# A change to a kernel

A Trainium2 kernel in Tile for eight cores. Each change is traced through the code before it is run; then its result is given, and at the end why.

## The inputs

From the reference program:

~~~python
kernel_name = 'mk_flamingo_gated_d1_seqx_r8_3b777a'
~~~

The reference program's inputs, by name, type and shape, before any split over the cores:

~~~text
x: bfloat16 [4, 256, 128]
ctx_2048: bfloat16 [4, 256, 256]
mask_BxS2_fk1: bfloat16 [4, 256]
g_xattn: bfloat16 [1]
g_ffn: bfloat16 [1]
L0_xattn_W_src: bfloat16 [256, 256]
L0_xattn_b_src: bfloat16 [256]
L0_xattn_W_tgt: bfloat16 [128, 128]
L0_xattn_b_tgt: bfloat16 [128]
L0_xattn_W_out: bfloat16 [128, 256]
L0_xattn_b_out: bfloat16 [128]
L0_ffn_router_w: bfloat16 [128, 8]
L0_ffn_router_b: bfloat16 [8]
L0_ffn_w1: bfloat16 [8, 128, 1024]
L0_ffn_b1: bfloat16 [8, 1024]
L0_ffn_w2: bfloat16 [8, 512, 128]
L0_ffn_b2: bfloat16 [8, 128]
~~~

## The kernel

This version passes the check below.

~~~python
from concourse import bass, mybir
BF = mybir.dt.bfloat16
F32 = mybir.dt.float32
I32 = mybir.dt.int32
U32 = mybir.dt.uint32
ALU = mybir.AluOpType
ACT = mybir.ActivationFunctionType
AX = mybir.AxisListType
def input_shard_spec():
    b = ("core_a", "core_b")
    return {
        "x": (b, "hbm", None),
        "ctx_2048": (b, None, None),
        "mask_BxS2_fk1": (b, None),
    }
def kernel(tc, ins, outs):
    nc = tc.nc
    out = outs[0]
    x, ctx, mask = ins["x"], ins["ctx_2048"], ins["mask_BxS2_fk1"]
    g_x, g_f = ins["g_xattn"], ins["g_ffn"]
    W_src, b_src = ins["L0_xattn_W_src"], ins["L0_xattn_b_src"]
    W_tgt, b_tgt = ins["L0_xattn_W_tgt"], ins["L0_xattn_b_tgt"]
    W_out, b_out = ins["L0_xattn_W_out"], ins["L0_xattn_b_out"]
    r_w, r_b = ins["L0_ffn_router_w"], ins["L0_ffn_router_b"]
    w1, b1 = ins["L0_ffn_w1"], ins["L0_ffn_b1"]
    w2, b2 = ins["L0_ffn_w2"], ins["L0_ffn_b2"]
    P = 128
    V, S, G, T = nc.vector, nc.scalar, nc.gpsimd, nc.tensor
    with tc.sbuf_pool(name="sb", bufs=1) as sb, tc.psum_pool(name="ps", bufs=7) as psp, tc.psum_pool(name="psw", bufs=1) as pswp, tc.manual_schedule():
        def bank(dt=F32):
            n = 512 if dt == F32 else 1024
            return psp.tile([P, n], dt, name="bank_bf" if dt == BF else "bank", tag="bank")
        def st(shape, dt, name):
            return sb.tile(shape, dt, name=name)
        def mm(out, lhsT, rhs, start, stop):
            T.matmul(out, lhsT=lhsT, rhs=rhs, start=start, stop=stop, skip_group_check=True)
        x_sb = st([P, P], BF, "x_sb")
        ctx_sb = st([P, 2, 256], BF, "ctx_sb")
        wsrc_sb = st([P, 2, 256], BF, "wsrc_sb")
        wtgt_sb = st([P, P], BF, "wtgt_sb")
        wout_sb = st([P, 256], BF, "wout_sb")
        mbc = st([P, 256], BF, "mbc")
        tmbc = st([P, P], BF, "tmbc")
        gg = st([P, 2], BF, "gg")
        bsrc = st([1, 256], BF, "bsrc")
        btgt = st([1, P], BF, "btgt")
        bout = st([1, P], BF, "bout")
        rb = st([P, 8], BF, "rb")
        rw = st([P, 8], BF, "rw")
        b1_sb = st([8, 1024], BF, "b1_sb")
        b2_sb = st([8, P], BF, "b2_sb")
        w1_sb = st([P, 8, 1024], BF, "w1_sb")
        w2_sb = st([P, 4, 8, P], BF, "w2_sb")
        ones = st([P, 512], BF, "ones")
        mones = st([P, P], BF, "mones")
        rones = st([P, P], BF, "rones")
        ident = st([P, P], BF, "ident")
        ident2 = st([P, P, 2], BF, "ident2")
        dsel = st([P, 8, P], BF, "dsel")
        pm = st([P, 2], F32, "pm")
        pmi = st([P, 2], I32, "pmi")
        iota8 = st([P, 8], F32, "iota8")
        epst = st([P, 1], F32, "epst")
        mone1 = st([P, 2], F32, "mone1")
        vaug = st([P, 2, 8, 17], BF, "vaug")
        nc.scalar.preload_act_table_set("natural_log_exp_and_others")
        nc.sync.dma_start(out=x_sb[:], in_=x[0, :, :])
        nc.scalar.dma_start(out=ctx_sb[:], in_=ctx[0, :, :].rearrange("(c p) f -> p c f", p=P))
        nc.sync.dma_start(out=wsrc_sb[:], in_=W_src[:, :].rearrange("(c p) f -> p c f", p=P))
        nc.scalar.dma_start(out=wtgt_sb[:], in_=W_tgt[:, :])
        pid = nc.sync.partition_id()
        nc.scalar.dma_start(out=wout_sb[:], in_=W_out[:, :])
        nc.sync.dma_start(out=tmbc[:], in_=mask[0, bass.ds((pid % 2) * P, P)].partition_broadcast(P))
        nc.sync.dma_start(out=gg[:, 0:1], in_=g_x[:].partition_broadcast(P))
        nc.sync.dma_start(out=gg[:, 1:2], in_=g_f[:].partition_broadcast(P))
        for e in range(0, 8, 2):
            nc.sync.dma_start(out=w1_sb[:, e : e + 2, :], in_=w1[e : e + 2, :, :].rearrange("e d f -> d e f"))
        for c in range(4):
            nc.sync.dma_start(out=w2_sb[:, c, :, :], in_=w2[:, c * P : (c + 1) * P, :].rearrange("e p d -> p e d"))
        G.dma_start(out=mbc[:], in_=mask[0, :].partition_broadcast(P))
        G.memset(ident[:], 1.0)
        G.affine_select(out=ident[:], in_=ident[:], pattern=[[-1, P]], compare_op=ALU.is_equal, fill=0.0, base=0, channel_multiplier=1)
        G.iota(pmi[:], pattern=[[0, 2]], base=0, channel_multiplier=1)
        G.dma_start(out=btgt[:], in_=b_tgt[:].unsqueeze(0))
        G.dma_start(out=bsrc[:], in_=b_src[:].unsqueeze(0))
        G.dma_start(out=bout[:], in_=b_out[:].unsqueeze(0))
        G.dma_start(out=rw[:], in_=r_w[:, :])
        G.dma_start(out=rb[:], in_=r_b[:].partition_broadcast(P))
        G.dma_start(out=b1_sb[:], in_=b1[:, :])
        G.dma_start(out=b2_sb[:], in_=b2[:, :])
        G.tensor_copy(ident2[:], ident[:].unsqueeze(2).to_broadcast([P, P, 2]))
        V.memset(ones[:], 1.0)
        V.memset(epst[:], 1e-5)
        V.memset(mone1[:], -1.0)
        V.memset(mones[:], -1.0)
        V.memset(rones[:], 1.0 / P)
        V.memset(vaug[:, :, :, 16:17], 1.0)
        V.tensor_scalar(out=pmi[:], in0=pmi[:], scalar1=16, scalar2=None, op0=ALU.bitwise_and)
        V.tensor_scalar(out=pm[:, 1:2], in0=pmi[:, 1:2], scalar1=1.0 / 64.0, scalar2=None, op0=ALU.mult)
        V.tensor_scalar(out=pm[:, 0:1], in0=pm[:, 1:2], scalar1=-1.0, scalar2=0.25, op0=ALU.mult, op1=ALU.add)
        warm = pswp.tile([P, 512], F32, name="warm")
        def fill(k, n=256):
            for _ in range(k):
                mm(warm[:, 0:n], ones[:, 0:P], ones[:, 0:n], True, True)
        def rstd_of(mv, nm):
            ln = st([P, 1], F32, nm + "_ln")
            rs = st([P, 1], F32, nm + "_rs")
            S.activation(ln[:], mv[:, 1:2], ACT.Ln, bias=epst[:])
            S.activation(rs[:], ln[:], ACT.Exp, scale=-0.5)
            return rs
        ctxT = st([P, 2, 256], BF, "ctxT")
        wkT = st([P, 2, P], BF, "wkT")
        wvT = st([P, 2, P], BF, "wvT")
        wqT = st([P, P], BF, "wqT")
        woT = st([P, 2, P], BF, "woT")
        xnT = st([P, P], BF, "xnT")
        mb = st([P, 256], BF, "mb")
        tmx = st([P, 2, P], BF, "tmx")
        kT = st([P, 256], BF, "kT")
        qx = st([P, 2, P], BF, "qx")
        xn = st([P, P], BF, "xn")
        bs1 = st([P, 6], F32, "bs1")
        mv1 = st([P, 2], F32, "mv1")
        fill(5, 512)
        V.bn_stats(bs1[:], x_sb[:])
        V.bn_aggr(mv1[:], bs1[:])
        rs1 = rstd_of(mv1, "ln1")
        ptA = bank(BF)
        for fc in range(2):
            for c in range(2):
                T.transpose(ptA[:, fc * 256 + c * P : fc * 256 + (c + 1) * P], ctx_sb[:, c, fc * P : (fc + 1) * P], ident[:])
        S.copy(ctxT[:, 0, :], ptA[:, 0:256])
        ptB = bank(BF)
        for fc in range(2):
            T.transpose(ptB[:, fc * P : (fc + 1) * P], wsrc_sb[:, 0, fc * P : (fc + 1) * P], ident[:])
        S.copy(wkT[:].rearrange("p a b -> p (a b)"), ptB[:, 0:256])
        T.transpose(ptB[:, 256 : 256 + P], wtgt_sb[:], ident[:])
        S.copy(wqT[:], ptB[:, 256 : 256 + P])
        V.tensor_scalar(out=xn[:], in0=x_sb[:], scalar1=mv1[:, 0:1], scalar2=rs1[:], op0=ALU.subtract, op1=ALU.mult)
        V.tensor_copy(ctxT[:, 1, :], ptA[:, 256:512])
        T.transpose(ptB[:, 256 + P : 512], xn[:], ident[:])
        V.tensor_copy(xnT[:], ptB[:, 256 + P : 512])
        V.tensor_scalar(out=mb[:], in0=mbc[:], scalar1=0.0, scalar2=-1e30, op0=ALU.is_equal, op1=ALU.mult)
        for i in range(2):
            V.tensor_scalar(out=tmx[:, i, :], in0=tmbc[:], scalar1=pm[:, i : i + 1], scalar2=None, op0=ALU.mult)
        pkq = bank()
        pk, pq = pkq[:, 0:256], pkq[:, 256 : 256 + P]
        mm(pq, btgt[:], ones[0:1, 0:P], True, False)
        mm(pk, bsrc[:, 0:P], ones[0:1, 0:256], False, False)
        for fc in range(2):
            mm(pk, wkT[:, fc, :], ctxT[:, fc, :], False, fc == 1)
        mm(pq, wqT[:], xnT[:], False, True)
        V.tensor_tensor(out=kT[:], in0=pk, in1=mbc[:], op=ALU.mult)
        V.tensor_tensor(out=qx[:], in0=pq.unsqueeze(1).to_broadcast([P, 2, P]), in1=tmx[:], op=ALU.mult)
        mx = st([P, 8], BF, "mx")
        R = st([P, 4, P, 2], BF, "R")
        at = st([P, 4, 2, 2, P], BF, "at")
        v1s = []
        for j in range(4):
            ps1 = bank()
            v1s.append(ps1[:].rearrange("p (i s) -> p i s", i=2))
            mm(v1s[j], ones[32 * j : 32 * j + 1, 0:P], mb[32 * j : 32 * j + 1, :].unsqueeze(1).to_broadcast([1, 2, 256]), True, False)
        for j in range(4):
            qd = slice(32 * j, 32 * j + 32)
            for i in range(2):
                mm(v1s[j][:, i, :], qx[qd, i, :], kT[qd, :], False, True)
        eg = st([P, 2], F32, "eg")
        tg = st([P, 2], F32, "tg")
        tgh = st([P, 1], F32, "tgh")
        G.tensor_scalar(out=eg[:], in0=gg[:], scalar1=40.0, scalar2=2.0, op0=ALU.min, op1=ALU.mult)
        S.activation(eg[:], eg[:], ACT.Exp)
        G.tensor_scalar(out=eg[:], in0=eg[:], scalar1=1.0, scalar2=None, op0=ALU.add)
        G.tensor_tensor(out=tg[:], in0=eg[:], in1=mone1[:], op=ALU.pow)
        G.tensor_scalar(out=tg[:], in0=tg[:], scalar1=-2.0, scalar2=1.0, op0=ALU.mult, op1=ALU.add)
        def make_R(j):
            (V if j >= 2 else G).tensor_tensor(
                out=R[:, j, :, :], in0=ident2[:], in1=mx[:, 2 * j : 2 * j + 2].unsqueeze(1).to_broadcast([P, P, 2]), op=ALU.mult
            )
        for j in range(4):
            V.tensor_reduce(out=mx[:, 2 * j : 2 * j + 2], in_=v1s[j], axis=AX.X, op=ALU.max)
            make_R(j)
        G.iota(iota8[:], pattern=[[1, 8]], base=0, channel_multiplier=0, allow_small_or_imprecise_dtypes=True)
        G.tensor_scalar(out=tgh[:], in0=tg[:, 1:2], scalar1=0.5, scalar2=None, op0=ALU.mult)
        G.iota(dsel[:], pattern=[[1, 8], [0, P]], base=0, channel_multiplier=0, allow_small_or_imprecise_dtypes=True)
        G.affine_select(out=dsel[:], in_=dsel[:], pattern=[[0, 8], [-1, P]], compare_op=ALU.is_equal, fill=-1.0, base=0, channel_multiplier=1)
        ptC = bank(BF)
        for fc in range(2):
            T.transpose(ptC[:, fc * P : (fc + 1) * P], wsrc_sb[:, 1, fc * P : (fc + 1) * P], ident[:])
        S.copy(wvT[:].rearrange("p a b -> p (a b)"), ptC[:, 0:256])
        for fc in range(2):
            T.transpose(ptC[:, 256 + fc * P : 256 + (fc + 1) * P], wout_sb[:, fc * P : (fc + 1) * P], ident[:])
        pv = bank()
        for c in range(2):
            mm(pv[:, 256 + c : 257 + c], mbc[0:1, c * P : (c + 1) * P], ones[0:1, 0:1], c == 0, True)
        mm(pv[:, 264:272], rones[:], rw[:], False, True)
        for c in range(2):
            mm(pv[:, c * P : (c + 1) * P], ones[0:1, 0:P], bsrc[:, P:256], False, False)
        mcol = st([P, 2], F32, "mcol")
        S.copy(mcol[:], pv[:, 256:258])
        fill(1, 512)
        for c in range(2):
            for fc in range(2):
                mm(pv[:, c * P : (c + 1) * P], ctxT[:, fc, c * P : (c + 1) * P], wvT[:, fc, :], False, fc == 1)
        for c in range(2):
            S.activation(vaug[:, c, :, 0:16], pv[:, c * P : (c + 1) * P].rearrange("p (h d) -> p h d", d=16), ACT.Copy, scale=mcol[:, c : c + 1])
        S.activation(woT[:].rearrange("p a b -> p (a b)"), ptC[:, 256:512], ACT.Copy, scale=tg[:, 0:1])
        boutg = st([1, P], BF, "boutg")
        S.activation(boutg[:], bout[:], ACT.Copy, scale=tg[0:1, 0:1])
        rwc = st([P, 8], F32, "rwc")
        V.tensor_tensor(out=rwc[:], in0=rw[:], in1=pv[:, 264:272], op=ALU.subtract)
        def scoresT(j):
            qd = slice(32 * j, 32 * j + 32)
            ps2 = bank()
            v2 = ps2[:].rearrange("p (c n) -> p c n", c=2)
            for c in range(2):
                mm(v2[:, c, :], mb[32 * j : 32 * j + 1, c * P : (c + 1) * P], ones[32 * j : 32 * j + 1, 0:256], c == 0, False)
            for c in range(2):
                mm(v2[:, c, :], kT[qd, c * P : (c + 1) * P], qx[qd, :, :].rearrange("p i t -> p (i t)"), False, False)
            return ps2
        def sub_exp(j, ps2):
            v2 = ps2[:].rearrange("p (c n) -> p c n", c=2)
            for c in range(2):
                mm(v2[:, c, :].rearrange("p (i t) -> p i t", i=2), mones[:], R[:, j, :, :].rearrange("p t i -> p i t"), False, True)
            S.activation(at[:, j, :, :, :].rearrange("p c i t -> p (c i t)"), ps2[:], ACT.Exp)
        def attnv(j):
            for i in range(2):
                for c in range(2):
                    mm(av[:, 2 * j + i, :], at[:, j, c, i, :], vaug[:, c, 2 * j + i, :], j == 0 and i == 0 and c == 0, c == 1)
        p2 = [scoresT(0), scoresT(1)]
        fill(2)
        sub_exp(0, p2[0])
        p2.append(scoresT(2))
        sub_exp(1, p2[1])
        p2.append(scoresT(3))
        pav = bank()
        av = pav[:, 0:136].rearrange("p (h d) -> p h d", d=17)
        sub_exp(2, p2[2])
        attnv(0)
        sub_exp(3, p2[3])
        attnv(1)
        px2 = bank()
        px2T = bank()
        mm(px2T[:, 0:P], x_sb[:], ident[:], True, False)
        mm(px2T[:, 0:P], boutg[:], ones[0:1, 0:P], False, False)
        mm(px2T[:, 0:P], woT[:, 0, :], xnT[:], False, False)
        mm(px2[:, 0:P], ident[:], x_sb[:], True, False)
        mm(px2[:, 0:P], ones[0:1, 0:P], boutg[:], False, False)
        mm(px2[:, 0:P], xnT[:], woT[:, 0, :], False, False)
        attnv(2)
        fill(1)
        attnv(3)
        fill(4)
        rc = st([P, 8], F32, "rc")
        V.reciprocal(rc[:].unsqueeze(2), av[:, :, 16:17])
        upd = st([P, 8, 16], BF, "upd")
        V.tensor_tensor(out=upd[:], in0=av[:, :, 0:16], in1=rc[:].unsqueeze(2).to_broadcast([P, 8, 16]), op=ALU.mult)
        pu = bank(BF)
        T.transpose(pu[:, 0:P], upd[:].rearrange("p h d -> p (h d)"), ident[:])
        fill(2)
        updT = st([P, P], BF, "updT")
        V.tensor_copy(updT[:], pu[:, 0:P])
        mm(px2T[:, 0:P], woT[:, 1, :], updT[:], False, True)
        mm(px2[:, 0:P], updT[:], woT[:, 1, :], False, True)
        x2T = st([P, P], F32, "x2T")
        S.copy(x2T[:], px2T[:, 0:P])
        x2 = st([P, P], F32, "x2")
        S.copy(x2[:], px2[:, 0:P])
        bs2 = st([P, 6], F32, "bs2")
        mv2 = st([P, 2], F32, "mv2")
        V.bn_stats(bs2[:], px2[:, 0:P])
        V.bn_aggr(mv2[:], bs2[:])
        rs2 = rstd_of(mv2, "ln2")
        fill(4)
        pl = bank()
        mm(pl[:, 0:8], x2T[:], rwc[:], True, True)
        x2n = st([P, P], BF, "x2n")
        G.tensor_scalar(out=x2n[:], in0=x2[:], scalar1=mv2[:, 0:1], scalar2=rs2[:], op0=ALU.subtract, op1=ALU.mult)
        nc.scalar.preload_act_table_set("exp_and_others")
        lg = st([P, 8], F32, "lg")
        V.scalar_tensor_tensor(out=lg[:], in0=pl[:, 0:8], scalar=rs2[:], in1=rb[:], op0=ALU.mult, op1=ALU.add)
        m8 = st([P, 8], F32, "m8")
        i8 = st([P, 8], U32, "i8")
        V.max(m8[:], lg[:])
        V.max_index(i8[:], m8[:], lg[:])
        D = st([P, 8, P], BF, "D")
        for q in range(2):
            V.tensor_scalar(out=D[:, 4 * q : 4 * q + 4, :], in0=dsel[:, 4 * q : 4 * q + 4, :], scalar1=i8[:, 0:1], scalar2=None, op0=ALU.is_equal)
        ohb = st([P, 8], BF, "ohb")
        V.tensor_scalar(out=ohb[:], in0=iota8[:], scalar1=i8[:, 0:1], scalar2=None, op0=ALU.is_equal)
        fill(8)
        xm = st([P, 8, P], BF, "xm")
        for q in range(2):
            pm_ = bank()
            mm(pm_[:], x2n[:], D[:, 4 * q : 4 * q + 4, :].rearrange("p e t -> p (e t)"), True, True)
            for r in range(2):
                e0 = 4 * q + 2 * r
                eng = S.copy if r == 0 else V.tensor_copy
                eng(xm[:, e0 : e0 + 2, :].rearrange("p e t -> p (e t)"), pm_[:, r * 256 : (r + 1) * 256])
        poh = bank()
        mm(poh[0:8, 0:P], ohb[:], ident[:], True, True)
        fill(2)
        ohT = st([8, P], BF, "ohT")
        ohT2 = st([8, P], BF, "ohT2")
        V.tensor_copy(ohT[:], poh[0:8, 0:P])
        V.tensor_scalar(out=ohT2[:], in0=poh[0:8, 0:P], scalar1=2.0, scalar2=None, op0=ALU.mult)
        aT = st([P, 4, P], BF, "aT")
        py = [None, None]
        def down(c):
            for q in range(2):
                if c == 0:
                    py[q] = bank()
                mm(py[q][:].rearrange("p (e d) -> p e d", e=4), aT[:, c, :], w2_sb[:, c, 4 * q : 4 * q + 4, :], c == 0, c == 3)
        for c in range(4):
            ph = bank()
            for e in range(8):
                for two in range(2):
                    f0 = two * 512 + c * P
                    mm(ph[:, two * P : (two + 1) * P], w1_sb[:, e, f0 : f0 + P], xm[:, e, :], e == 0 and two == 0, False)
            for two in range(2):
                f0 = two * 512 + c * P
                mm(ph[:, two * P : (two + 1) * P], b1_sb[:, f0 : f0 + P], ohT[:], False, True)
            th = st([P, P], BF, f"th{c}")
            S.activation(th[:], ph[:, P : 2 * P], ACT.Tanh, scale=0.5)
            V.scalar_tensor_tensor(out=aT[:, c, :], in0=th[:], scalar=1.0, in1=ph[:, 0:P], op0=ALU.add, op1=ALU.mult)
            if c > 0:
                down(c - 1)
        pz = bank()
        mm(pz[:, 0:P], ohT2[:], b2_sb[:], True, False)
        fill(3)
        down(3)
        yb = st([P, 8, P], BF, "yb")
        S.copy(yb[:, 0:4, :].rearrange("p e d -> p (e d)"), py[0][:])
        V.tensor_copy(yb[:, 4:8, :].rearrange("p e d -> p (e d)"), py[1][:])
        for e in range(8):
            mm(pz[:, 0:P], D[:, e, :], yb[:, e, :], False, e == 7)
        fin = st([P, P], BF, "fin")
        V.scalar_tensor_tensor(out=fin[:], in0=pz[:, 0:P], scalar=tgh[:], in1=x2[:], op0=ALU.mult, op1=ALU.add)
        every = st([P, 8, P], BF, "every")
        with tc.collective(replica_groups=[list(range(8))], shared_outs=[every[:]], sems=1) as cc:
            (recv,) = cc.sems
            cc.remote_dma_broadcast_einops(every[:], fin[:], remote_sem=recv, repeat="R (i k) d -> S (R i) k d", sizes={"k": 8})
            cc.wait_inc(recv, 16, acquire=[every[:]])
        nc.sync.dma_start(out=out[:, :, :].rearrange("b s d -> (b s) d").rearrange("(p k) d -> p k d", k=8), in_=every[:])
~~~

## The check

Each version is built for the chip and then run in the instruction-level simulator with its race detector on. The run must end, and the outputs must be finite and agree with the reference within bounds. A version can fail by a data race, a semaphore race, a deadlock, NaN or inf, wrong values, a read of memory that it has not written, or a refusal by the build. The simulator fills memory that was never written with NaN and refuses most reads of bytes that still belong to an earlier tile. Tile gives a tile its slot at its first write; tiles of one tag take their slots in the order in which the code first writes them, while other ready work may be reordered; a deadlock over slots is found when the kernel is built.

## Change 1, to the kernel above

~~~diff
--- before.py
+++ after.py
@@ -47,8 +47,10 @@
         bout = st([1, P], BF, "bout")
         rb = st([P, 8], BF, "rb")
         rw = st([P, 8], BF, "rw")
-        b1_sb = st([8, 1024], BF, "b1_sb")
-        b2_sb = st([8, P], BF, "b2_sb")
+        b1_sb = st([P, 1024], BF, "b1_sb")
+        b2_sb = st([P, P], BF, "b2_sb")
+        ohT = st([P, P], BF, "ohT")
+        ohT2 = st([P, P], BF, "ohT2")
         w1_sb = st([P, 8, 1024], BF, "w1_sb")
         w2_sb = st([P, 4, 8, P], BF, "w2_sb")
         ones = st([P, 512], BF, "ones")
@@ -70,9 +72,9 @@
         nc.scalar.dma_start(out=wtgt_sb[:], in_=W_tgt[:, :])
         pid = nc.sync.partition_id()
         nc.scalar.dma_start(out=wout_sb[:], in_=W_out[:, :])
+        nc.scalar.dma_start(out=gg[:, 0:1], in_=g_x[:].partition_broadcast(P))
+        nc.scalar.dma_start(out=gg[:, 1:2], in_=g_f[:].partition_broadcast(P))
         nc.sync.dma_start(out=tmbc[:], in_=mask[0, bass.ds((pid % 2) * P, P)].partition_broadcast(P))
-        nc.sync.dma_start(out=gg[:, 0:1], in_=g_x[:].partition_broadcast(P))
-        nc.sync.dma_start(out=gg[:, 1:2], in_=g_f[:].partition_broadcast(P))
         for e in range(0, 8, 2):
             nc.sync.dma_start(out=w1_sb[:, e : e + 2, :], in_=w1[e : e + 2, :, :].rearrange("e d f -> d e f"))
         for c in range(4):
@@ -86,8 +88,12 @@
         G.dma_start(out=bout[:], in_=b_out[:].unsqueeze(0))
         G.dma_start(out=rw[:], in_=r_w[:, :])
         G.dma_start(out=rb[:], in_=r_b[:].partition_broadcast(P))
-        G.dma_start(out=b1_sb[:], in_=b1[:, :])
-        G.dma_start(out=b2_sb[:], in_=b2[:, :])
+        G.memset(b1_sb[:], 0.0)
+        G.memset(b2_sb[:], 0.0)
+        G.memset(ohT[:], 0.0)
+        G.memset(ohT2[:], 0.0)
+        G.dma_start(out=b1_sb[0:8, :], in_=b1[:, :])
+        G.dma_start(out=b2_sb[0:8, :], in_=b2[:, :])
         G.tensor_copy(ident2[:], ident[:].unsqueeze(2).to_broadcast([P, P, 2]))
         V.memset(ones[:], 1.0)
         V.memset(epst[:], 1e-5)
@@ -125,45 +131,39 @@
         V.bn_stats(bs1[:], x_sb[:])
         V.bn_aggr(mv1[:], bs1[:])
         rs1 = rstd_of(mv1, "ln1")
-        ptA = bank(BF)
-        for fc in range(2):
-            for c in range(2):
-                T.transpose(ptA[:, fc * 256 + c * P : fc * 256 + (c + 1) * P], ctx_sb[:, c, fc * P : (fc + 1) * P], ident[:])
-        S.copy(ctxT[:, 0, :], ptA[:, 0:256])
-        ptB = bank(BF)
-        for fc in range(2):
-            T.transpose(ptB[:, fc * P : (fc + 1) * P], wsrc_sb[:, 0, fc * P : (fc + 1) * P], ident[:])
-        S.copy(wkT[:].rearrange("p a b -> p (a b)"), ptB[:, 0:256])
-        T.transpose(ptB[:, 256 : 256 + P], wtgt_sb[:], ident[:])
-        S.copy(wqT[:], ptB[:, 256 : 256 + P])
+        V.tensor_scalar(out=mb[:], in0=mbc[:], scalar1=0.0, scalar2=-1e30, op0=ALU.is_equal, op1=ALU.mult)
         V.tensor_scalar(out=xn[:], in0=x_sb[:], scalar1=mv1[:, 0:1], scalar2=rs1[:], op0=ALU.subtract, op1=ALU.mult)
-        V.tensor_copy(ctxT[:, 1, :], ptA[:, 256:512])
-        T.transpose(ptB[:, 256 + P : 512], xn[:], ident[:])
-        V.tensor_copy(xnT[:], ptB[:, 256 + P : 512])
-        V.tensor_scalar(out=mb[:], in0=mbc[:], scalar1=0.0, scalar2=-1e30, op0=ALU.is_equal, op1=ALU.mult)
+        def flip(dst_engine, dst, blocks):
+            pt = bank(BF)
+            n = len(blocks) * P
+            for k, blk in enumerate(blocks):
+                T.transpose(pt[:, k * P : (k + 1) * P], blk, ident[:])
+            return lambda: dst_engine(dst, pt[:, 0:n])
+        e0 = flip(S.copy, ctxT[:, 0, :], [ctx_sb[:, c, 0:P] for c in range(2)])
+        e1 = flip(V.tensor_copy, ctxT[:, 1, :], [ctx_sb[:, c, P : 2 * P] for c in range(2)])
+        e0()
+        e1()
+        e2 = flip(S.copy, wkT[:].rearrange("p a b -> p (a b)"), [wsrc_sb[:, 0, fc * P : (fc + 1) * P] for fc in range(2)])
+        e3 = flip(V.tensor_copy, xnT[:], [xn[:]])
+        e4 = flip(V.tensor_copy, wqT[:], [wtgt_sb[:]])
+        e2()
+        e3()
+        e4()
+        e5 = flip(S.copy, wvT[:].rearrange("p a b -> p (a b)"), [wsrc_sb[:, 1, fc * P : (fc + 1) * P] for fc in range(2)])
+        e5()
         for i in range(2):
             V.tensor_scalar(out=tmx[:, i, :], in0=tmbc[:], scalar1=pm[:, i : i + 1], scalar2=None, op0=ALU.mult)
-        pkq = bank()
-        pk, pq = pkq[:, 0:256], pkq[:, 256 : 256 + P]
+        fill(1, 512)
+        pkb = bank()
+        pqb = bank()
+        pk, pq = pkb[:, 0:256], pqb[:, 0:P]
         mm(pq, btgt[:], ones[0:1, 0:P], True, False)
-        mm(pk, bsrc[:, 0:P], ones[0:1, 0:256], False, False)
+        mm(pk, bsrc[:, 0:P], ones[0:1, 0:256], True, False)
         for fc in range(2):
             mm(pk, wkT[:, fc, :], ctxT[:, fc, :], False, fc == 1)
         mm(pq, wqT[:], xnT[:], False, True)
         V.tensor_tensor(out=kT[:], in0=pk, in1=mbc[:], op=ALU.mult)
         V.tensor_tensor(out=qx[:], in0=pq.unsqueeze(1).to_broadcast([P, 2, P]), in1=tmx[:], op=ALU.mult)
-        mx = st([P, 8], BF, "mx")
-        R = st([P, 4, P, 2], BF, "R")
-        at = st([P, 4, 2, 2, P], BF, "at")
-        v1s = []
-        for j in range(4):
-            ps1 = bank()
-            v1s.append(ps1[:].rearrange("p (i s) -> p i s", i=2))
-            mm(v1s[j], ones[32 * j : 32 * j + 1, 0:P], mb[32 * j : 32 * j + 1, :].unsqueeze(1).to_broadcast([1, 2, 256]), True, False)
-        for j in range(4):
-            qd = slice(32 * j, 32 * j + 32)
-            for i in range(2):
-                mm(v1s[j][:, i, :], qx[qd, i, :], kT[qd, :], False, True)
         eg = st([P, 2], F32, "eg")
         tg = st([P, 2], F32, "tg")
         tgh = st([P, 1], F32, "tgh")
@@ -172,103 +172,112 @@
         G.tensor_scalar(out=eg[:], in0=eg[:], scalar1=1.0, scalar2=None, op0=ALU.add)
         G.tensor_tensor(out=tg[:], in0=eg[:], in1=mone1[:], op=ALU.pow)
         G.tensor_scalar(out=tg[:], in0=tg[:], scalar1=-2.0, scalar2=1.0, op0=ALU.mult, op1=ALU.add)
+        e6 = flip(lambda o, i: S.activation(o, i, ACT.Copy, scale=tg[:, 0:1]), woT[:].rearrange("p a b -> p (a b)"), [wout_sb[:, fc * P : (fc + 1) * P] for fc in range(2)])
+        pv = bank()
+        for c in range(2):
+            mm(pv[:, 256 + c : 257 + c], mbc[0:1, c * P : (c + 1) * P], ones[0:1, 0:1], c == 0, True)
+        for c in range(2):
+            mm(pv[:, c * P : (c + 1) * P], ones[0:1, 0:P], bsrc[:, P:256], False, False)
+        mm(pv[:, 258:266], rones[:], rw[:], False, True)
+        for c in range(2):
+            for fc in range(2):
+                mm(pv[:, c * P : (c + 1) * P], ctxT[:, fc, c * P : (c + 1) * P], wvT[:, fc, :], False, fc == 1)
+        pvs = st([P, 10], F32, "pvs")
+        S.copy(pvs[:], pv[:, 256:266])
+        mcol = pvs[:, 0:2]
+        for c in range(2):
+            S.activation(vaug[:, c, :, 0:16], pv[:, c * P : (c + 1) * P].rearrange("p (h d) -> p h d", d=16), ACT.Copy, scale=mcol[:, c : c + 1])
+        e6()
+        boutg = st([1, P], BF, "boutg")
+        S.activation(boutg[:], bout[:], ACT.Copy, scale=tg[0:1, 0:1])
+        rwc = st([P, 8], F32, "rwc")
+        mx = st([P, 8], BF, "mx")
+        R = st([P, 4, P, 2], BF, "R")
+        at = st([P, 4, 2, 2, P], BF, "at")
+        qd = [slice(32 * j, 32 * j + 32) for j in range(4)]
+        q1 = [slice(32 * j, 32 * j + 1) for j in range(4)]
+        v1s = [None] * 4
+        def seed1(j):
+            ps1 = bank()
+            v1s[j] = ps1[:].rearrange("p (i s) -> p i s", i=2)
+            mm(v1s[j], ones[q1[j], 0:P], mb[q1[j], :].unsqueeze(1).to_broadcast([1, 2, 256]), True, False)
+        def score1(js):
+            for i in range(2):
+                for j in js:
+                    mm(v1s[j][:, i, :], qx[qd[j], i, :], kT[qd[j], :], False, True)
+        for j in range(3):
+            seed1(j)
+        score1(range(3))
+        V.tensor_reduce(out=mx[:, 0:2], in_=v1s[0], axis=AX.X, op=ALU.max)
+        v2s = [bank()[:].rearrange("p (c n) -> p c n", c=2) for j in range(4)]
+        for c in range(2):
+            for j in range(4):
+                mm(v2s[j][:, c, :], mb[q1[j], c * P : (c + 1) * P], ones[q1[j], 0:256], c == 0, False)
+        seed1(3)
+        score1([3])
+        for c in range(2):
+            for j in range(4):
+                mm(v2s[j][:, c, :], kT[qd[j], c * P : (c + 1) * P], qx[qd[j], :, :].rearrange("p i t -> p (i t)"), False, False)
         def make_R(j):
             (V if j >= 2 else G).tensor_tensor(
                 out=R[:, j, :, :], in0=ident2[:], in1=mx[:, 2 * j : 2 * j + 2].unsqueeze(1).to_broadcast([P, P, 2]), op=ALU.mult
             )
-        for j in range(4):
+        make_R(0)
+        for j in range(1, 4):
             V.tensor_reduce(out=mx[:, 2 * j : 2 * j + 2], in_=v1s[j], axis=AX.X, op=ALU.max)
             make_R(j)
+        V.tensor_tensor(out=rwc[:], in0=rw[:], in1=pvs[:, 2:10], op=ALU.subtract)
         G.iota(iota8[:], pattern=[[1, 8]], base=0, channel_multiplier=0, allow_small_or_imprecise_dtypes=True)
         G.tensor_scalar(out=tgh[:], in0=tg[:, 1:2], scalar1=0.5, scalar2=None, op0=ALU.mult)
         G.iota(dsel[:], pattern=[[1, 8], [0, P]], base=0, channel_multiplier=0, allow_small_or_imprecise_dtypes=True)
         G.affine_select(out=dsel[:], in_=dsel[:], pattern=[[0, 8], [-1, P]], compare_op=ALU.is_equal, fill=-1.0, base=0, channel_multiplier=1)
-        ptC = bank(BF)
-        for fc in range(2):
-            T.transpose(ptC[:, fc * P : (fc + 1) * P], wsrc_sb[:, 1, fc * P : (fc + 1) * P], ident[:])
-        S.copy(wvT[:].rearrange("p a b -> p (a b)"), ptC[:, 0:256])
-        for fc in range(2):
-            T.transpose(ptC[:, 256 + fc * P : 256 + (fc + 1) * P], wout_sb[:, fc * P : (fc + 1) * P], ident[:])
-        pv = bank()
-        for c in range(2):
-            mm(pv[:, 256 + c : 257 + c], mbc[0:1, c * P : (c + 1) * P], ones[0:1, 0:1], c == 0, True)
-        mm(pv[:, 264:272], rones[:], rw[:], False, True)
-        for c in range(2):
-            mm(pv[:, c * P : (c + 1) * P], ones[0:1, 0:P], bsrc[:, P:256], False, False)
-        mcol = st([P, 2], F32, "mcol")
-        S.copy(mcol[:], pv[:, 256:258])
-        fill(1, 512)
-        for c in range(2):
-            for fc in range(2):
-                mm(pv[:, c * P : (c + 1) * P], ctxT[:, fc, c * P : (c + 1) * P], wvT[:, fc, :], False, fc == 1)
-        for c in range(2):
-            S.activation(vaug[:, c, :, 0:16], pv[:, c * P : (c + 1) * P].rearrange("p (h d) -> p h d", d=16), ACT.Copy, scale=mcol[:, c : c + 1])
-        S.activation(woT[:].rearrange("p a b -> p (a b)"), ptC[:, 256:512], ACT.Copy, scale=tg[:, 0:1])
-        boutg = st([1, P], BF, "boutg")
-        S.activation(boutg[:], bout[:], ACT.Copy, scale=tg[0:1, 0:1])
-        rwc = st([P, 8], F32, "rwc")
-        V.tensor_tensor(out=rwc[:], in0=rw[:], in1=pv[:, 264:272], op=ALU.subtract)
-        def scoresT(j):
-            qd = slice(32 * j, 32 * j + 32)
-            ps2 = bank()
-            v2 = ps2[:].rearrange("p (c n) -> p c n", c=2)
+        def sub_exp(j):
             for c in range(2):
-                mm(v2[:, c, :], mb[32 * j : 32 * j + 1, c * P : (c + 1) * P], ones[32 * j : 32 * j + 1, 0:256], c == 0, False)
-            for c in range(2):
-                mm(v2[:, c, :], kT[qd, c * P : (c + 1) * P], qx[qd, :, :].rearrange("p i t -> p (i t)"), False, False)
-            return ps2
-        def sub_exp(j, ps2):
-            v2 = ps2[:].rearrange("p (c n) -> p c n", c=2)
-            for c in range(2):
-                mm(v2[:, c, :].rearrange("p (i t) -> p i t", i=2), mones[:], R[:, j, :, :].rearrange("p t i -> p i t"), False, True)
-            S.activation(at[:, j, :, :, :].rearrange("p c i t -> p (c i t)"), ps2[:], ACT.Exp)
+                mm(v2s[j][:, c, :].rearrange("p (i t) -> p i t", i=2), mones[:], R[:, j, :, :].rearrange("p t i -> p i t"), False, True)
+            S.activation(at[:, j, :, :, :].rearrange("p c i t -> p c (i t)"), v2s[j], ACT.Exp)
         def attnv(j):
             for i in range(2):
                 for c in range(2):
                     mm(av[:, 2 * j + i, :], at[:, j, c, i, :], vaug[:, c, 2 * j + i, :], j == 0 and i == 0 and c == 0, c == 1)
-        p2 = [scoresT(0), scoresT(1)]
         fill(2)
-        sub_exp(0, p2[0])
-        p2.append(scoresT(2))
-        sub_exp(1, p2[1])
-        p2.append(scoresT(3))
-        pav = bank()
-        av = pav[:, 0:136].rearrange("p (h d) -> p h d", d=17)
-        sub_exp(2, p2[2])
-        attnv(0)
-        sub_exp(3, p2[3])
-        attnv(1)
+        sub_exp(0)
+        fill(1)
+        sub_exp(1)
         px2 = bank()
         px2T = bank()
         mm(px2T[:, 0:P], x_sb[:], ident[:], True, False)
         mm(px2T[:, 0:P], boutg[:], ones[0:1, 0:P], False, False)
         mm(px2T[:, 0:P], woT[:, 0, :], xnT[:], False, False)
+        sub_exp(2)
         mm(px2[:, 0:P], ident[:], x_sb[:], True, False)
         mm(px2[:, 0:P], ones[0:1, 0:P], boutg[:], False, False)
         mm(px2[:, 0:P], xnT[:], woT[:, 0, :], False, False)
+        pav = bank()
+        av = pav[:, 0:136].rearrange("p (h d) -> p h d", d=17)
+        attnv(0)
+        sub_exp(3)
+        attnv(1)
         attnv(2)
-        fill(1)
+        fill(2)
         attnv(3)
         fill(4)
         rc = st([P, 8], F32, "rc")
         V.reciprocal(rc[:].unsqueeze(2), av[:, :, 16:17])
         upd = st([P, 8, 16], BF, "upd")
         V.tensor_tensor(out=upd[:], in0=av[:, :, 0:16], in1=rc[:].unsqueeze(2).to_broadcast([P, 8, 16]), op=ALU.mult)
-        pu = bank(BF)
-        T.transpose(pu[:, 0:P], upd[:].rearrange("p h d -> p (h d)"), ident[:])
+        updT = st([P, P], BF, "updT")
+        flip(V.tensor_copy, updT[:], [upd[:].rearrange("p h d -> p (h d)")])()
         fill(2)
-        updT = st([P, P], BF, "updT")
-        V.tensor_copy(updT[:], pu[:, 0:P])
+        mm(px2[:, 0:P], updT[:], woT[:, 1, :], False, True)
         mm(px2T[:, 0:P], woT[:, 1, :], updT[:], False, True)
-        mm(px2[:, 0:P], updT[:], woT[:, 1, :], False, True)
         x2T = st([P, P], F32, "x2T")
         S.copy(x2T[:], px2T[:, 0:P])
-        x2 = st([P, P], F32, "x2")
-        S.copy(x2[:], px2[:, 0:P])
         bs2 = st([P, 6], F32, "bs2")
         mv2 = st([P, 2], F32, "mv2")
         V.bn_stats(bs2[:], px2[:, 0:P])
         V.bn_aggr(mv2[:], bs2[:])
+        x2 = st([P, P], F32, "x2")
+        S.copy(x2[:], px2[:, 0:P])
         rs2 = rstd_of(mv2, "ln2")
         fill(4)
         pl = bank()
@@ -287,30 +296,21 @@
             V.tensor_scalar(out=D[:, 4 * q : 4 * q + 4, :], in0=dsel[:, 4 * q : 4 * q + 4, :], scalar1=i8[:, 0:1], scalar2=None, op0=ALU.is_equal)
         ohb = st([P, 8], BF, "ohb")
         V.tensor_scalar(out=ohb[:], in0=iota8[:], scalar1=i8[:, 0:1], scalar2=None, op0=ALU.is_equal)
-        fill(8)
+        fill(10)
         xm = st([P, 8, P], BF, "xm")
-        for q in range(2):
+        for q in range(4):
             pm_ = bank()
-            mm(pm_[:], x2n[:], D[:, 4 * q : 4 * q + 4, :].rearrange("p e t -> p (e t)"), True, True)
-            for r in range(2):
-                e0 = 4 * q + 2 * r
-                eng = S.copy if r == 0 else V.tensor_copy
-                eng(xm[:, e0 : e0 + 2, :].rearrange("p e t -> p (e t)"), pm_[:, r * 256 : (r + 1) * 256])
+            mm(pm_[:, 0:256], x2n[:], D[:, 2 * q : 2 * q + 2, :].rearrange("p e t -> p (e t)"), True, True)
+            eng = S.copy if q % 2 == 0 else V.tensor_copy
+            eng(xm[:, 2 * q : 2 * q + 2, :].rearrange("p e t -> p (e t)"), pm_[:, 0:256])
         poh = bank()
         mm(poh[0:8, 0:P], ohb[:], ident[:], True, True)
-        fill(2)
-        ohT = st([8, P], BF, "ohT")
-        ohT2 = st([8, P], BF, "ohT2")
-        V.tensor_copy(ohT[:], poh[0:8, 0:P])
-        V.tensor_scalar(out=ohT2[:], in0=poh[0:8, 0:P], scalar1=2.0, scalar2=None, op0=ALU.mult)
+        fill(1)
+        V.tensor_copy(ohT[0:8, :], poh[0:8, 0:P])
+        V.tensor_scalar(out=ohT2[0:8, :], in0=poh[0:8, 0:P], scalar1=2.0, scalar2=None, op0=ALU.mult)
         aT = st([P, 4, P], BF, "aT")
-        py = [None, None]
-        def down(c):
-            for q in range(2):
-                if c == 0:
-                    py[q] = bank()
-                mm(py[q][:].rearrange("p (e d) -> p e d", e=4), aT[:, c, :], w2_sb[:, c, 4 * q : 4 * q + 4, :], c == 0, c == 3)
-        for c in range(4):
+        py = []
+        def up(c):
             ph = bank()
             for e in range(8):
                 for two in range(2):
@@ -322,15 +322,25 @@
             th = st([P, P], BF, f"th{c}")
             S.activation(th[:], ph[:, P : 2 * P], ACT.Tanh, scale=0.5)
             V.scalar_tensor_tensor(out=aT[:, c, :], in0=th[:], scalar=1.0, in1=ph[:, 0:P], op0=ALU.add, op1=ALU.mult)
-            if c > 0:
-                down(c - 1)
+        def down(c):
+            for q in range(4):
+                if c == 0:
+                    py.append(bank())
+                mm(py[q][:, 0:256].rearrange("p (e d) -> p e d", e=2), aT[:, c, :], w2_sb[:, c, 2 * q : 2 * q + 2, :], c == 0, c == 3)
+        up(0)
+        up(1)
+        down(0)
+        up(2)
+        up(3)
+        down(1)
+        down(2)
         pz = bank()
         mm(pz[:, 0:P], ohT2[:], b2_sb[:], True, False)
-        fill(3)
         down(3)
         yb = st([P, 8, P], BF, "yb")
-        S.copy(yb[:, 0:4, :].rearrange("p e d -> p (e d)"), py[0][:])
-        V.tensor_copy(yb[:, 4:8, :].rearrange("p e d -> p (e d)"), py[1][:])
+        for q in range(4):
+            eng = S.copy if q % 2 == 0 else V.tensor_copy
+            eng(yb[:, 2 * q : 2 * q + 2, :].rearrange("p e d -> p (e d)"), py[q][:, 0:256])
         for e in range(8):
             mm(pz[:, 0:P], D[:, e, :], yb[:, e, :], False, e == 7)
         fin = st([P, P], BF, "fin")
~~~

### Trace

1. Hunks in order.
- `b1_sb`, `b2_sb` grow to 128 partitions. `ohT`, `ohT2` become [P, P] and are declared early.
- The `gg` DMAs go to the scalar queue.
- G memsets for the four padded tiles; the DMAs now fill rows 0:8.
- Transposes go through `flip`, one "bank" tile each; `mb` moves up; `pk` and `pq` get separate banks.
- `pv` work moves earlier; `pvs` [P, 10] replaces `mcol` and the direct PSUM read for `rwc`.
- Scores are regrouped: `v1s[0..2]`, four `v2s`, then `v1s[3]`; `px2`/`pav` are reordered.
- `xm` uses four half-bank tiles; `py` becomes four; `up`/`down` are reordered; `yb` takes four copies.

2. Padded tiles. Does K=128 read unwritten rows? `G.memset(b1_sb[:], 0.0)` covers all partitions, then `G.dma_start(out=b1_sb[0:8, :], ...)` overwrites eight; Tile orders this overlap. `ohT` and `ohT2` are zeroed by G, and V writes `[0:8, :]` later. The products `b1_sb[:, f0:f0+P]` by `ohT[:]` and `ohT2[:]` by `b2_sb[:]` add 0·0 on rows 8..127. The old late declarations of `ohT` are removed, so no second tile shadows the zeroed one. Free size per partition is unchanged for b1 and b2; growth is nil apart from small `pvs`.

3. `gg` on the ACT queue: two disjoint columns, read by G's `min` through a tile dependency. The register `pid` stays on sync, where `tmbc` uses it.

4. `flip`. Is `pt` late-bound? Each call has its own `pt` and `n`, so the lambdas are separate. Content: `e0` takes `ctx_sb[:, c, 0:P]` into columns c·128, matching fc=0; `e1` gives fc=1. `e2`/`e5` give the K and V halves of `W_src`; `e4` wqT; `e3` xnT after `xn` is written. `e6` passes `woT` and `pt[:, 0:256]` to `S.activation` with `scale=tg[:, 0:1]`, and `tg` is finished on G above that line. Each transpose is a full unit-step row of bf16, an even count, so the paired half-word writes described in the Trainium skill's PSUM page land in place.

5. Bank slots, 7 in number, counted by first write:
- 1..6 e0..e5; 7 pq, 8 pk, 9 e6, 10 pv; 11, 12, 13 `v1s[0..2]`; 14..17 `v2s[0..3]`; 18 `v1s[3]`.
- Counting seven tiles back, 8 has e0, 9 e1, 10 e2, 11 e3, 12 e4, 13 e5: all copies issued already.
- 14 has pq and 15 pk, read by `qx` and `kT`. 16 has e6: `e6()` stands before `seed1`. 17 has pv: its last readers are `S.copy(pvs...)` and the two `vaug` activations, since `rwc` reads `pvs`.

6. Is `seed1(3)` a deadlock? At that moment 11..17 hold all seven slots, so 18 needs one of them released, such as `v1s[0]`. Its last reader, `V.tensor_reduce(out=mx[:, 0:2], in_=v1s[0], ...)`, is printed before the `v2s` writes and needs only `score1(range(3))`, earlier on PE. No later PE work is needed, so the slot frees. Putting `rwc` after the reductions does not hold a bank.

7. Later slots. For 19 px2T and 20 px2 the tiles seven back are `v1s[1]` and `v1s[2]`, reduced by V in the `range(1, 4)` loop. For 21 pav the tile seven back is `v2s[0]`, freed by `sub_exp(0)`'s Exp. For 22 the `updT` flip, 23 `pl` and 24..27 `pm_`, the tiles seven back are `v2s[1]`, `v2s[2]`, `v2s[3]`, `v1s[3]`, px2T and px2, all read. For 28 `poh` it is pav, read by `rc` and `upd`. 29, 30 are ph0, ph1; 31..34 `py` replace the `pm_` banks; 35 ph2 replaces `poh`; 36 ph3 replaces ph0; 37 pz replaces ph1. Every reader precedes its reuse. At most four `py` plus three others live together. With the one `warm` bank the pools total eight.

8. Accumulation bits. The Trainium skill's PSUM page states that a `first_mm` clears the whole bank's bits on the written quadrants, without clearing data.
- `v2s[j]`: c=0 starts and clears; c=1 finds bits clear in columns 256..511 and overwrites. The order c outer, j inner changes nothing, because each j has its own bank. The kT·qx and `mones` products then add.
- `v1s[j]`: the seed writes all 512 columns, then both i halves add.
- `pv`: start at column 256 only. Column 257, columns 0..255 and 258..265 each overwrite once; the wvT products add on 0..255. No second start intervenes.
- `pk` and `pq` each have a start in their own bank.
- `pav`: one start, then c=0 overwrites and c=1 adds per head.
- `py[q]` starts at c=0, stops at c=3; `pz` starts with b2.

9. Row tiles. Different j use different row groups, and now sit side by side in `score1` and the `v2s` loops. Is one bank hit by two? `v1s[j]` and `v2s[j]` are separate tiles per j, so neighbouring row tiles write different banks. The full-height `mones` product in one bank comes after. When `v1s[3]` (row 3) reuses the bank of `v1s[0]` (row 0), the V reduction stands between.

10. Shapes. `pvs` column 0..9 is pv 256..265, so `mcol` is 0:2 and `rwc` takes 2:10, eight wide. The Exp output `at[:, j]` as "p c (i t)" is [P, 2, 256], equal to `v2s[j]`. `xm[:, 2q:2q+2]` is 256 wide against `pm_[:, 0:256]`; `py[q]` as e=2, d=128 matches `w2_sb[:, c, 2q:2q+2, :]`, and `yb` copies back the same pairs. No G instruction has a PSUM operand.

11. Engine loops. S runs the `eg` Exp before e6; G computes `tg` between; PE's `px2T` waits on `boutg`, issued on S ahead of the attention Exps. `down(0)` needs `aT` column 0 from `up(0)`, and `down(3)` follows `up(3)`. `mb` on V waits only for the `mbc` DMA. `S.copy(x2)` against `V.bn_stats` in one bank is a pair that Tile serializes. No cycle is found.

12. Weighing. The riskiest new access is `seed1(3)`, taking an eighth bank while seven are held; the `tensor_reduce` of `v1s[0]` printed before it closes it. The padded matmuls are closed by the four memsets. No fault was found, so the forecast is that the version will pass.

Verdict before the run: it passes the check (chance of passing: 88 in 100).

### Result

The version passed the check.

## Why change 1 passed

A near version read memory that it had not written, or went out of bounds:

~~~text
concourse.bass_interp.WorkerFailure: Worker process crashed during simulation: 1 (exit code 1), 2 (exit code 1), 3 (exit code 1), 4 (exit code 1), 5 (exit code 1), 6 (exit code 1), 7 (exit code 1), 8 (exit code 1)
Worker 1 raised RuntimeError: Attempt to read data for psum tensor bank_252 (id: 11) accessed memory that's partially uninitialized
(The other workers' errors are in this exception's `raised`, and on stderr.)
~~~

From that version to this one:

~~~diff
--- before.py
+++ after.py
@@ -179,10 +179,10 @@
         for c in range(2):
             mm(pv[:, c * P : (c + 1) * P], ones[0:1, 0:P], bsrc[:, P:256], False, False)
-        mm(pv[:, 264:272], rones[:], rw[:], False, True)
+        mm(pv[:, 258:266], rones[:], rw[:], False, True)
         for c in range(2):
             for fc in range(2):
                 mm(pv[:, c * P : (c + 1) * P], ctxT[:, fc, c * P : (c + 1) * P], wvT[:, fc, :], False, fc == 1)
-        pvs = st([P, 16], F32, "pvs")
-        S.copy(pvs[:], pv[:, 256:272])
+        pvs = st([P, 10], F32, "pvs")
+        S.copy(pvs[:], pv[:, 256:266])
         mcol = pvs[:, 0:2]
         for c in range(2):
@@ -227,5 +227,5 @@
             V.tensor_reduce(out=mx[:, 2 * j : 2 * j + 2], in_=v1s[j], axis=AX.X, op=ALU.max)
             make_R(j)
-        V.tensor_tensor(out=rwc[:], in0=rw[:], in1=pvs[:, 8:16], op=ALU.subtract)
+        V.tensor_tensor(out=rwc[:], in0=rw[:], in1=pvs[:, 2:10], op=ALU.subtract)
         G.iota(iota8[:], pattern=[[1, 8]], base=0, channel_multiplier=0, allow_small_or_imprecise_dtypes=True)
         G.tensor_scalar(out=tgh[:], in0=tg[:, 1:2], scalar1=0.5, scalar2=None, op0=ALU.mult)
~~~

The place most easily broken is the new single evacuation of `pv`'s tail. `S.copy(pvs[:], pv[:, 256:266])` reads ten columns of a fresh tile, and each needs a writer. The loop over `pv[:, 256 + c : 257 + c]` writes 256 and 257, and `mm(pv[:, 258:266], rones[:], rw[:], False, True)` writes 258 to 265. Nothing lies between them, and `pvs[:, 2:10]` picks the same eight columns for `rwc`.

In the near version the product went to `pv[:, 264:272]` while the copy took `pv[:, 256:272]`. Columns 258 to 263, six of sixteen, had no writer. Its message names a psum tensor `bank_252` as "partially uninitialized"; that tile is `pv`, since only these lines differ and `pv` is the only PSUM tile in them. The rule comes from the message and the check: every PSUM byte that is read must have been written in that tile.

The other risk, `seed1(3)` asking for an eighth tile of seven slots, is closed by the `tensor_reduce` of `v1s[0]` printed before the `v2s` writes.

The trace in hindsight. The forecast was right. Steps 8 and 10 decided it together: step 8 lists the writers of columns 256, 257 and 258..265, and step 10 matches `pvs` 0..9 to `pv` 256..265, so ten read columns have ten written ones. The trace did not ask whether that copy spans a gap, and step 12 called `seed1(3)` the riskiest access, though the neighbouring failure lay in the `pv` copy.

Recounted: the 37 bank tiles and the seven held at the eighteenth first write agree with the code.

The pass settles, for the checker, the doubts over slots, padded rows and bits in steps 2, 5, 6 and 8; it settles nothing about row tiles on a chip.

To carry over. When several narrow PSUM reads are merged into one contiguous copy, list the columns that matmuls wrote in that tile and check that the copied range has no gap, then check that the later slices of the copy use the shifted offsets.
